# A change to a kernel

A Trainium2 kernel in Tile. Each change is traced through the code before it is run; then its result is given, and at the end why.

## The inputs

From the reference program:

~~~python
kernel_name = 'mk_metaformer_d4_conv_nhwc96_8481a1'
~~~

The reference program's inputs, by name, type and shape:

~~~text
x: float32 [4, 64, 64, 96]
L0_conv_ln_gamma: float32 [96]
L0_conv_ln_beta: float32 [96]
L0_conv_W_in: float32 [96, 4896]
L0_conv_b_in: float32 [4896]
L0_conv_W_out: float32 [96, 96]
L0_conv_b_out: float32 [96]
L0_ffn_W1: float32 [384, 96]
L0_ffn_b1: float32 [384]
L0_ffn_W2: float32 [96, 384]
L0_ffn_b2: float32 [96]
L1_conv_in_proj_w: float32 [384, 96]
L1_conv_conv_w: float32 [192, 1, 3, 3]
L1_conv_conv_b: float32 [192]
L1_conv_x_proj_weight: float32 [4, 38, 192]
L1_conv_dt_projs_weight: float32 [4, 192, 6]
L1_conv_dt_projs_bias: float32 [4, 192]
L1_conv_A_logs: float32 [768, 16]
L1_conv_Ds: float32 [768]
L1_conv_out_norm_w: float32 [192]
L1_conv_out_norm_b: float32 [192]
L1_conv_out_proj_w: float32 [96, 192]
L1_ffn_W1: float32 [384, 96]
L1_ffn_b1: float32 [384]
L1_ffn_W2: float32 [96, 384]
L1_ffn_b2: float32 [96]
L2_conv_in_proj_w: float32 [384, 96]
L2_conv_conv_w: float32 [192, 1, 3, 3]
L2_conv_conv_b: float32 [192]
L2_conv_x_proj_weight: float32 [4, 38, 192]
L2_conv_dt_projs_weight: float32 [4, 192, 6]
L2_conv_dt_projs_bias: float32 [4, 192]
L2_conv_A_logs: float32 [768, 16]
L2_conv_Ds: float32 [768]
L2_conv_out_norm_w: float32 [192]
L2_conv_out_norm_b: float32 [192]
L2_conv_out_proj_w: float32 [96, 192]
L2_ffn_W1: float32 [384, 96]
L2_ffn_b1: float32 [384]
L2_ffn_W2: float32 [96, 384]
L2_ffn_b2: float32 [96]
L3_conv_in_proj_w: float32 [384, 96]
L3_conv_conv_w: float32 [192, 1, 3, 3]
L3_conv_conv_b: float32 [192]
L3_conv_x_proj_w: float32 [4, 38, 192]
L3_conv_dt_w: float32 [4, 192, 6]
L3_conv_dt_b: float32 [4, 192]
L3_conv_A_logs: float32 [768, 16]
L3_conv_Ds: float32 [768]
L3_conv_ln_g: float32 [192]
L3_conv_ln_b: float32 [192]
L3_conv_out_proj_w: float32 [96, 192]
L3_ffn_W1: float32 [384, 96]
L3_ffn_b1: float32 [384]
L3_ffn_W2: float32 [96, 384]
L3_ffn_b2: float32 [96]
~~~

## The kernel

This version passes the check below. Parts that the changes do not touch are left out, as marked.

~~~python
from contextlib import ExitStack
import numpy as np
import concourse.bass as bass
import concourse.tile as tile
from concourse import mybir
from concourse._compat import with_exitstack
from concourse.masks import make_identity
F32 = mybir.dt.float32
F16 = mybir.dt.float16
BF16 = mybir.dt.bfloat16
F8 = mybir.dt.float8e5
AF = mybir.ActivationFunctionType
ALU = mybir.AluOpType
NB = 4
HW = 64
L = HW * HW
C = 96
NS = 16
DI = 192
R = 6
HID = 4 * C
T = 1024
MM = 512
G = MM // 128
NSTRIP = L // MM
SR = MM // HW
NSEG = L // T
PAD = HW + 2
CHUNKS = (((0, 0), (64, 1)), ((64, 0), (0, 1)), ((128, 0), (128, 1)))
NB3 = 96
NC2 = 2 * NS
XPW = NB3 + 2 * R
W_IN = 0
W_OUT = W_IN + 6 * 128
W_CW = W_OUT + 2 * C
W_CB = W_CW + 9 + 6
W_DTB = W_CB + 2
W_AL = W_DTB + 6
W_DS = W_AL + 6 * NS
W_LN = W_DS + 6
W_XP = W_LN + 4
W_SSM = W_XP + 6 * XPW
LG, LQ = C // 32, NS // 4
LT = LG * LQ
L0_GATE = 2 * C
L0_OUT = L0_GATE + C
L0_BIAS = L0_OUT + C
L0_BO = L0_BIAS + 3 * LT + 2 + 3
L0_N = L0_BO + C
F_W2 = HID
F_B1 = F_W2 + 3 * C
F_B2 = F_B1 + 3
F_N = F_B2 + C
class InOrder:
    def __init__(self, tc, engine):
        self.tc, self.engine, self.last = tc, engine, None
    def __getattr__(self, name):
        f = getattr(self.engine, name)
        def call(*a, **k):
            ins = f(*a, **k).ins
            if self.last is not None:
                self.tc.add_manual_dep(
                    ins,
                    self.last,
                    mybir.DependencyInfo(mybir.DependencyClass.NoSync, mybir.DependencyReason.DATA),
                    reason="in order",
                )
            self.last = ins.name
        return call
class Chain:
    def __init__(self, gen, need=False):
        self.gen, self.need, self.done = gen, need, False
@with_exitstack
def metaformer(ctx: ExitStack, tc: tile.TileContext, x, l0_ab, l0_rest, ssm, ffn, out):
    nc = tc.nc
    pe, act, dve, pool, sp = (
        InOrder(tc, e) for e in (nc.tensor, nc.scalar, nc.vector, nc.gpsimd, nc.sync)
    )
    pools = {
        n: ctx.enter_context(tc.tile_pool(name=f"sb{n}", bufs=n)) for n in (1, 2, 3, 4, 5, 6, 13)
    }
    dram = ctx.enter_context(tc.tile_pool(name="dram", bufs=6, space=bass.MemoryType.DRAM))
    pbc = ctx.enter_context(tc.tile_pool(name="pbc", bufs=2, space=bass.MemoryType.PSUM))
    def sb(bufs, tag, shape, dtype=F32):
        return pools[bufs].tile(shape, dtype, tag=tag, name=tag)
    def const(name, shape, dtype=F32):
        return pools[1].tile(shape, dtype, name=name)
    wides = []
    def wide():
        return wides[0].tile([128, T], F32, tag="bc", name="bc")
    banks = {"free": 2, "back": 0, "pool": pbc}
    def bank(name):
        banks["free"] -= 1
        return banks["pool"].tile([128, MM], F32, tag="ps", name=name)
    def release():
        banks["back"] += 1
    def settle():
        banks["free"] += banks["back"]
        banks["back"] = 0
    def exp_and_ln():
        act.preload_act_table_set("natural_log_exp_and_others")
    def pump(chain):
        if chain is None or chain.done:
            return False
        if callable(chain.need):
            if not chain.need():
                return False
        elif chain.need and banks["free"] < 1:
            return False
        try:
            chain.need = next(chain.gen)
        except StopIteration:
            chain.done = True
        return True
    def drain(chain, others=lambda: None, until=lambda: False):
        while chain is not None and not chain.done and not until():
            if not pump(chain):
                others()
            settle()
    exp_and_ln()
    ident = const("ident", [128, 128])
    make_identity(nc, ident)
    twice = const("twice", [128, 128])
# ... lines 124 to 127 left out
    stacked = twice[:, 0:64]
# ... lines 129 to 147 left out
    for layer in range(4):
# ... lines 149 to 159 left out
    class Norm:
        def __init__(self):
            t = sb(13, "norm", [128, 3, G])
            self.v, self.r, self.nm = (t[:, i, :] for i in range(3))
        def measure(self, src, width, e):
            st = sb(5, "st", [128, G, 6])
            mv = sb(5, "mv", [128, G, 2])
# ... lines 167 to 176 left out
        def settle(self):
            act.activation(self.r, self.r, AF.Exp, scale=-0.5)
            yield
            refine(self.r, self.v)
            pool.tensor_tensor(self.nm, self.nm, self.r, ALU.mult)
    def refine(r, v):
        t = sb(5, "t", [128, G])
        pool.tensor_tensor(t, r, r, ALU.mult)
        pool.tensor_tensor(t, t, v, ALU.mult)
        pool.tensor_scalar(t, t, -0.5, 1.5, ALU.mult, ALU.add)
        pool.tensor_tensor(r, r, t, ALU.mult)
    def normalise(dst, src, width, r, nm):
        for g in range(G):
            act.activation(
                dst[:, g, 0:width],
                src[:, g, 0:width],
                AF.Identity,
                bias=nm[:, g : g + 1],
                scale=r[:, g : g + 1],
            )
    def transpose_strip(ps, src, lo, hi):
        for g in range(G):
            pe.transpose(ps[0 : hi - lo, 128 * g : 128 * g + 128], src[:, g, lo:hi], ident)
    def tokens(d, s):
        return d[s * MM : (s + 1) * MM, :].rearrange("(g p) c -> p g c", p=128)
    class Weights:
        def __init__(self, layer):
            self.layer, self.xp = layer, None
            self.w = sb(2, "w", [128, W_XP])
            sp.dma_start(out=self.w, in_=ssm[layer - 1, :, 0:W_XP])
        def derive(self):
            w = self.w
            self.decay = sb(2, "decay", [128, 6 * NS])
            act.activation(self.decay, w[:, W_AL:W_DS], AF.Exp)
            dve.tensor_scalar(self.decay, self.decay, -1.0, None, ALU.mult)
            skip = sb(2, "skip", [128, 3])
            dve.tensor_tensor(skip, w[:, W_DS : W_DS + 3], w[:, W_DS + 3 : W_DS + 6], ALU.add)
            self.skip = sb(2, "skipd", [128, 3, 64])
            for c in range(3):
                dve.tensor_scalar(self.skip[:, c, :], stacked, skip[:, c : c + 1], None, ALU.mult)
        def load_xp(self):
            if self.xp is None:
                self.xp = sb(1, "xp", [128, 6 * XPW])
                sp.dma_start(out=self.xp, in_=ssm[self.layer - 1, :, W_XP:W_SSM])
        def derive_taps(self, some):
            if 0 in some:
                self.lo = sb(1, "tap_lo", [128, 9, 128])
                self.hi = sb(1, "tap_hi", [128, 6, 128])
            for t in some:
                src, dst = (ident, self.lo[:, t, :]) if t < 9 else (twice, self.hi[:, t - 9, :])
                act.activation(dst, src, AF.Copy, scale=self.w[:, W_CW + t : W_CW + t + 1])
    weights = {}
    class Image:
        pass
    def join_orders(im, s, hold):
        yr, yc = hold["in"].pop(s)
        if s + 1 < NSTRIP:
            load_y(im, s + 1, hold)
        cols_a, part_c = hold["cols"]
        yt = sb(2, "yt", [128, G, DI])
        def join(ps, g):
            t0, r0 = 128 * g, SR * s + 2 * g
            o, hi = ps[:, g % 2, 0:128], ps[:, g % 2, 128:DI]
            pe.matmul(o, yr[:, t0 : t0 + 128], ident, start=True, stop=False)
            for r in range(2):
                v = cols_a.rearrange("p (c r) -> p r c", r=HW)[:, r0 + r, :]
                pe.matmul(o[64 * r : 64 * r + 64], v, ident, start=False, stop=True)
            yield
            pe.matmul(hi, yc[:, t0 : t0 + 128], ident[0:64, 0:64], start=True, stop=False)
            for r in range(2):
                for k in range(2):
                    p = slice(64 * k, 64 * k + 64)
                    v = part_c.rearrange("p (c r) -> p r c", r=HW)[p, r0 + r, :]
                    q = 64 * r + 32 * k
                    pe.matmul(
                        hi[q : q + 32], v, ident[p, p], start=False, stop=True, tile_position=(64 * k, q)
                    )
        for pair in range(2):
            ps = bank("y_t")[:, 0 : 2 * DI].rearrange("p (g c) -> p g c", g=2)
            yield from join(ps, 2 * pair)
            yield
            yield from join(ps, 2 * pair + 1)
            yield
            act.copy(yt[:, 2 * pair : 2 * pair + 2, :], ps)
            release()
            yield pair == 0
        yield
# ... lines 264 to 266 left out
    def mixer_out(im, layer, s, hold):
        w = weights[layer].w
        yt, norm = hold.pop(("y", s))
        zl, zh, xr = load_z(im, s)
# ... lines 271 to 293 left out
        ps = bank("out_proj")
# ... lines 295 to 308 left out
    def load_x(im, s):
        xr = sb(2, "xr", [128, G, C])
        sp.dma_start(out=xr, in_=tokens(im.x, s))
        return xr
    def load_y(im, s, hold):
        t = slice(s * MM, (s + 1) * MM)
        yr, yc = sb(3, "pad0", [128, MM]), sb(3, "pad1", [64, MM])
        sp.dma_start(out=yc, in_=im.y[2, 0:64, t])
        sp.dma_start(out=yr[0:64], in_=im.y[0, 0:64, t])
        sp.dma_start(out=yr[64:128], in_=im.y[1, 0:64, t])
        hold["in"][s] = yr, yc
    def load_z(im, s):
        t = slice(s * MM, (s + 1) * MM)
        zl, zh = sb(2, "zl", [128, MM]), sb(2, "zh", [64, MM])
        sp.dma_start(out=zl, in_=im.z[0:128, t])
        sp.dma_start(out=zh, in_=im.z[128:DI, t])
        return zl, zh, load_x(im, s)
    def measure_x(im, s, hold):
        x1 = load_x(im, s)
        yield
        yield
        norm = Norm()
        yield from norm.measure(x1, C, 1e-5)
        hold["x", s] = x1, norm
    def feed_forward(im, layer, s, hold, dst):
        w1, w2, b = ffw[layer]
        x1, norm = hold.pop(("x", s))
# ... lines 336 to 341 left out
        ps = bank("ff_xt")
# ... lines 343 to 367 left out
        ps = bank("ff_y")
# ... lines 369 to 404 left out
        ps = bank("in_xt")
# ... lines 406 to 410 left out
    def project_in(im, layer, s, hold):
        w, xt = weights[layer].w, hold["xt"]
        pads = [sb(3, f"pad{i}", [128, SR + 2, PAD]) for i in range(2)]
        before = hold["pads"].get(s - 1)
        for i, p in enumerate(pads):
# ... lines 416 to 418 left out
            if s == 0:
                pool.memset(p[0:m, 0, :], 0.0)
            if s == NSTRIP - 1:
                pool.memset(p[0:m, SR + 1, :], 0.0)
        hold["pads"][s] = pads
        inner = slice(1, 1 + HW)
        for i, p in enumerate(pads):
            yield True
            ps = bank("in_proj")
            pe.matmul(ps, w[0:C, W_IN + 128 * i : W_IN + 128 * i + 128], xt, start=True, stop=True)
            yield
            v = ps.rearrange("p (h w) -> p h w", w=HW)
            m = 128 if i == 0 else 64
            act.copy(p[0:m, 1 : 1 + SR, inner], v[0:m])
            if i == 1:
                act.copy(p[64:128, 0:SR, inner], v[64:128])
            if before is not None:
                act.copy(before[i][0:m, SR + 1, inner], v[0:m, 0, :])
                act.copy(p[0:m, 0, inner], before[i][0:m, SR, inner])
            release()
        zs = []
        for i, m in ((0, 128), (1, 64)):
            yield True
            o = W_IN + 256 + 128 * i
            ps = bank("z")
            pe.matmul(ps[0:m], w[0:C, o : o + m], xt, start=True, stop=True)
            yield
            z = sb(2, "zl" if i == 0 else "zh", [m, MM])
            act.copy(z, ps[0:m])
            release()
            zs.append(z)
        hold["z"][s] = zs
    def take_in(im, layer, s, hold):
        yield from normalise_in(im, s, hold)
        yield
        yield from project_in(im, layer, s, hold)
    def gate_z(im, s, hold):
        if s < NSTRIP:
            for z in hold["z"][s]:
                act.activation(z, z, AF.Silu)
    def store_z(im, s, hold):
        if s < NSTRIP:
            t = slice(s * MM, (s + 1) * MM)
            for z, a in zip(hold["z"].pop(s), (0, 128)):
                sp.dma_start(out=im.z[a : a + z.shape[0], t], in_=z)
    def convolve(im, layer, s, hold):
        lo, hi = hold["pads"].pop(s)
        taps = weights[layer]
        w = taps.w
        raw = []
        groups = (
            [(taps.lo[:, t, :], lo[:, t // 3 : t // 3 + SR, t % 3 : t % 3 + HW]) for t in range(9)],
            [(taps.hi[:, t, :], hi[:, 0:SR, t : t + HW]) for t in range(3)]
            + [(taps.hi[0:64, 3 + t, :], hi[0:64, 2 : 2 + SR, t : t + HW]) for t in range(3)],
        )
        for i, group in enumerate(groups):
            ps = bank("conv")
            for at, (lhs, rhs) in enumerate(group):
                pe.matmul(ps, lhs, rhs, start=at == 0, stop=at == len(group) - 1)
                yield
            v = sb(1, f"u{i}", [128, MM])
            act.copy(v, ps)
            release()
            yield i == 0
            raw.append(v)
        for i, v in enumerate(raw):
            act.activation(v, v, AF.Silu, bias=w[:, W_CB + i : W_CB + i + 1])
        gate_z(im, s + 1, hold)
        exp_and_ln()
        yield
        yield
        store_z(im, s + 1, hold)
        t = slice(s * MM, (s + 1) * MM)
        cols_a, part_c = hold["cols"]
        sp.dma_start(out=im.u[0, 0:64, t], in_=raw[0][0:64])
        sp.dma_start(out=im.u[1, 0:64, t], in_=raw[0][64:128])
        sp.dma_start(out=im.u[2, 0:64, t], in_=raw[1][0:64])
        for p, src, dst, c0, nc_ in (
            (slice(0, 128), raw[0], cols_a, 0, HW),
            (slice(0, 64), raw[1], part_c, 0, HW // 2),
            (slice(64, 128), raw[1], part_c, HW // 2, HW // 2),
        ):
            pool.tensor_copy(
                dst[p].rearrange("p (c r) -> p r c", r=HW)[:, SR * s : SR * s + SR, :],
                src[p].rearrange("p (r c) -> p r c", c=HW)[:, :, c0 : c0 + nc_],
            )
            if p.start or p.stop == 128:
                yield
        if s == NSTRIP - 1:
            yield
            sp.dma_start(out=im.u[1, 64:128, :], in_=cols_a[0:64])
            sp.dma_start(out=im.u[0, 64:128, :], in_=cols_a[64:128])
            for k in range(2):
                sp.dma_start(
                    out=im.u[2, 64:128, k * L // 2 : (k + 1) * L // 2],
                    in_=part_c[64 * k : 64 * k + 64],
                )
    def between(im, layer, dst=None):
        hold = {"in": {}, "pads": {}, "z": {}}
        new = dram.tile([L, C], F32, tag="x", name="x") if dst is None else dst
        def columns():
            return sb(1, "cols_a", [128, L]), sb(1, "part_c", [128, L // 2])
        def first():
            if layer:
                cols_a, part_c = hold["cols"] = columns()
                sp.dma_start(out=cols_a[0:64], in_=im.y[1, 64:128, :])
                sp.dma_start(out=cols_a[64:128], in_=im.y[0, 64:128, :])
# ... lines 526 to 534 left out
        done = {"y": 0, "x": 0, "end": 0}
        def joins():
            for s in range(NSTRIP):
                yield lambda: done["x"] > s - 2
                yield True
                yield from join_orders(im, s, hold)
                done["y"] += 1
        def mixers():
            for s in range(NSTRIP):
                yield lambda: done["end"] > s - 2 and (layer == 0 or done["y"] > s)
                if layer:
                    yield from mixer_out(im, layer, s, hold)
                else:
                    yield from measure_x(im, s, hold)
                done["x"] += 1
        def feeds():
            for s in range(NSTRIP):
                yield lambda: done["x"] > s
                yield from feed_forward(im, layer, s, hold, new)
                done["end"] += 1
        yield [Chain(f()) for f in (feeds, mixers, joins)[: 3 if layer else 2]]
        if dst is not None:
            return
        def second():
            if layer + 1 not in weights:
                weights[layer + 1] = Weights(layer + 1)
                for _ in range(4):
                    yield
                weights[layer + 1].derive()
                for t in range(0, 15, 3):
                    yield
                    weights[layer + 1].derive_taps(range(t, t + 3))
            im.x = new
            im.u = dram.tile([3, 128, L], F32, tag="u", name="u")
            im.z = dram.tile([DI, L], F32, tag="z", name="z")
            hold["cols"] = columns()
            hold["in"][0] = load_x(im, 0)
            yield
            yield
        yield [Chain(second())]
        done = {"in": 0, "out": 0}
        def takes():
            for s in range(NSTRIP):
                yield lambda: done["out"] > s - 3
                yield from take_in(im, layer + 1, s, hold)
                done["in"] += 1
        def convolves():
            yield lambda: done["in"] > 0
            gate_z(im, 0, hold)
            exp_and_ln()
            yield
            yield
            store_z(im, 0, hold)
            for s in range(NSTRIP):
                yield lambda: done["in"] > min(s + 1, NSTRIP - 1)
                yield True
                yield from convolve(im, layer + 1, s, hold)
                done["out"] += 1
        yield [Chain(f()) for f in (convolves, takes)]
    class Job:
        def __init__(self, rounds, rate=1.4):
            self.rounds, self.rate, self.credit = rounds, rate, 0.0
            self.chains, self.done = [], False
        def step(self):
            self.credit = min(self.credit + self.rate, 3.0)
            while self.credit >= 1 and not self.done:
                self.credit -= 1
                while not self.done and all(c.done for c in self.chains):
                    self.chains = next(self.rounds, None)
                    self.done = self.chains is None
                if self.done:
                    break
                for c in self.chains:
                    pump(c)
        def finish(self):
            while not self.done:
                self.step()
                settle()
    class Item:
        def __init__(self, im, layer, d, seg, chunk):
            self.im, self.layer, self.d, self.seg, self.chunk = im, layer, d, seg, chunk
            self.first, self.last = (seg == 0, seg == NSEG - 1) if d == 0 else (seg == NSEG - 1, seg == 0)
    class Segment:
        pass
    def load_segment(item):
        sg = Segment()
        t = slice(item.seg * T, (item.seg + 1) * T)
        sg.steps = False
        sg.us = [sb(4, "u", [128, T]) for _ in range(3)]
        for c in range(3):
            sp.dma_start(out=sg.us[c], in_=item.im.u[c, :, t])
        weights[item.layer].load_xp()
        sg.bs = sb(2, "bs", [NB3, T], BF16)
        sg.cs = dram.tile([NC2, T], F32, tag="cs", name="cs")
        return sg
    def prepare_segment(item, sg):
        xp = weights[item.layer].xp
        rows = sg.rows = sb(1, "rows", [128, T])
        for k in range(2):
            cols = slice(k * MM, (k + 1) * MM)
            ps = bank("x_proj")
            for c in range(3):
                o = (3 * item.d + c) * XPW
                pe.matmul(
                    ps[0:XPW], xp[:, o : o + XPW], sg.us[c][:, cols], start=c == 0, stop=c == 2
                )
                if c:
                    yield
            bs = sg.bs[:, cols]
            act.copy(rows[0:XPW, cols], ps[0:XPW])
            sg.steps = k == 1
            act.copy(bs[0:32], ps[0:32])
            yield
            rem = rows[64:96, cols]
            dve.tensor_tensor(rem, ps[0:32], bs[0:32], ALU.subtract)
            release()
            yield
            for p in (32, 64):
                act.copy(bs[p : p + 32], rem)
            yield k == 0
        sp.dma_start(out=sg.cs, in_=rows[NC2 : 2 * NC2])
        pool.tensor_tensor(sg.bs[64:96], rows[64:96], sg.bs[64:96], ALU.subtract)
    def prepare_chunk(item):
        w, sg = weights[item.layer].w, item.sg
        i = 3 * item.d + item.chunk
        bias = w[:, W_DTB + i : W_DTB + i + 1]
        f = w[NB3 : NB3 + 2 * R, W_IN + 128 * i : W_IN + 128 * (i + 1)]
        delta, du = sb(2, "delta", [128, T]), sb(2, "du", [128, T])
        for k in range(2):
            cols = slice(k * MM, (k + 1) * MM)
            ps = bank("dt_proj")
            pe.matmul(ps, f, sg.rows[NB3 : NB3 + 2 * R, cols], start=True, stop=True)
            yield
            act.activation(delta[:, cols], ps, AF.Identity, bias=bias)
            release()
            yield k == 0
        act.activation(delta, delta, AF.Softplus)
        exp_and_ln()
        yield
        yield
        pool.tensor_tensor(du, delta, sg.us[item.chunk], ALU.mult)
        item.delta, item.du = delta, du
    def next_segment(items):
        sg = load_segment(items[0])
        for i in items:
            i.sg = sg
        yield
        yield
        yield True
        yield from prepare_segment(items[0], sg)
    def scans(stages, jobs, pac):
        items = [
            Item(im, layer, d, seg if d == 0 else NSEG - 1 - seg, chunk)
            for im, layer in stages
            for d in range(2)
            for seg in range(NSEG)
            for chunk in range(3)
        ]
        at = lambda q: items[q] if 0 <= q < len(items) else None
        sg = load_segment(items[0])
        for i in items[:3]:
            i.sg = sg
        drain(Chain(prepare_segment(items[0], sg), True))
        drain(Chain(prepare_chunk(items[0]), True))
        tiles = [(i, n) for i in items for n in range(NS)]
        last = len(tiles) - 1
        live = {}
        carries = {}
        per = 2 * NSEG * 3
        def start(i):
            if i.first:
                carries[i.chunk] = sb(2, f"carry{i.chunk}", [128, NS])
                pool.memset(carries[i.chunk], 0.0)
            i.carry = carries[i.chunk]
        def c_rows(k):
            i, n = tiles[k]
            c = live[k, "c"] = sb(6, "c", [128, T])
            for half in range(2):
                row = NS * half + n
                sp.dma_start(
                    out=c[64 * half : 64 * half + 64],
                    in_=i.sg.cs[row : row + 1, :].to_broadcast([64, T]),
                )
        def decays(k):
            i, n = tiles[k]
            da = live[k, "da"] = sb(3, "da", [128, T])
            at = (3 * i.d + i.chunk) * NS + n
            act.activation(da, i.delta, AF.Exp, scale=weights[i.layer].decay[:, at : at + 1])
        def b_rows(k):
            i, n = tiles[k]
            b = live[k, "b"] = wide()
            for half in range(2):
                cols = slice(half * MM, (half + 1) * MM)
                pe.matmul(
                    b[:, cols], sel[:, n, :], i.sg.bs[:, cols], start=True, stop=True
                )
        def times_b(k):
            i, n = tiles[k]
            b = live[k, "b"]
            dve.tensor_tensor(b, i.du, b, ALU.mult)
        def scan(k):
            i, n = tiles[k]
            da, b = live.pop((k, "da")), live.pop((k, "b"))
            h = live[k, "h"] = sb(4, "h", [128, T])
            step = slice(None, None, -1 if i.d else 1)
            dve.tensor_tensor_scan(
                h[:, step],
                da[:, step],
                b[:, step],
                initial=i.carry[:, n : n + 1],
# ... lines 745 to 747 left out
        def carry(k):
            i, n = tiles[k]
            if not i.last:
                end = 0 if i.d else T - 1
                act.copy(i.carry[:, n : n + 1], live[k, "h"][:, end : end + 1])
        def times_c(k):
            i, n = tiles[k]
            c = live[k, "c"]
            pool.tensor_tensor(c, live[k, "h"], c, ALU.mult)
        def add_quarters(i, v, lhs, start, stop):
            for k in range(2):
                for j in range(2):
                    p = slice(64 * j, 64 * j + 64)
                    o = 64 * (j ^ k)
                    pe.matmul(
                        i.acc[o : o + 64, j * MM : (j + 1) * MM],
                        lhs[p],
                        v[p, k * MM : (k + 1) * MM],
                        start=start,
                        stop=stop,
                        tile_position=(64 * j, o),
                    )
        def accumulate(k):
            i, n = tiles[k]
            h = live.pop((k, "c"))
            if n == 0:
                i.acc = pac.tile([128, T], F32, tag="acc", name="acc")
                if i.d == 0:
                    add_quarters(i, i.sg.us[i.chunk], weights[i.layer].skip[:, i.chunk, :], True, False)
                else:
                    add_quarters(i, i.yf, stacked, True, False)
            add_quarters(i, h, stacked, False, n == NS - 1)
        def take(i):
            i.y = sb(2, "y", [128, T])
            act.copy(i.y, i.acc)
        def store(i):
            for j in range(2):
                for k in range(2):
                    o = 64 * (j ^ k)
                    t = i.seg * T + k * MM
                    sp.dma_start(
                        out=i.im.y[i.chunk, 64 * j : 64 * j + 64, t : t + MM],
                        in_=i.y[o : o + 64, j * MM : (j + 1) * MM],
                    )
        chain = segment = None
        start(items[0])
        for k in range(2):
            c_rows(k)
            b_rows(k)
        decays(0)
        working = []
        def work():
            while working and working[0].done:
                working.pop(0)
            if working:
                working[0].step()
        half = NS // 2
        for j in range(len(tiles) // 2 + 2):
            q, m = divmod(j, half)
            a, b = 2 * j, 2 * j + 1
            on = b <= last
            if on:
                item = items[q]
                nxt = at(q + 1)
                if m == 0:
                    if q % per == 0:
                        item.im.y = dram.tile([3, 128, L], F32, tag="y", name="y")
                        working += jobs[q // per]
                    if item.chunk == 2:
                        drain(segment, work, lambda: nxt.sg.steps)
                    chain = Chain(prepare_chunk(nxt), True) if nxt is not None else None
                if item.chunk == 1 and m == 2 and at(q + 2) is not None:
                    if q % per == per - 2:
                        for job in jobs[q // per][:1]:
                            while not job.done:
                                work()
                                settle()
                    segment = Chain(next_segment(items[q + 2 : q + 5]))
                if m == 4 and nxt is not None:
                    start(nxt)
                    if nxt.d == 1:
                        nxt.yf = sb(2, "y", [128, T])
                        t = slice(nxt.seg * T, (nxt.seg + 1) * T)
                        sp.dma_start(out=nxt.yf, in_=nxt.im.y[nxt.chunk, :, t])
            def beside(n):
                pump(chain)
                pump(segment)
                if n == 13:
                    drain(chain, work)
                    if item.chunk == 2:
                        drain(segment, work)
                work()
                settle()
            if on:
                decays(b)
            for k in (a - 2, b - 2):
                if 0 <= k <= last:
                    carry(k)
            if a + 2 <= last:
                decays(a + 2)
            if 0 <= b - 2 <= last:
                times_c(b - 2)
                del live[a - 2, "h"], live[b - 2, "h"]
            for k in (a - 4, b - 4):
                if 0 <= k <= last:
                    accumulate(k)
                if k + 6 <= last:
# ... lines 855 to 867 left out
            if b + 2 <= last:
                b_rows(b + 2)
            if m == 1 and q >= 1:
                take(items[q - 1])
                store(items[q - 1])
        while working:
            work()
            settle()
    def gated(images, job, pac):
        blocks = [sb(4, "u", [128, T]) for _ in range(4)] + [sb(2, "w", [128, T])]
        for i, v in enumerate(blocks):
            n = min(T, 3 * LT * 128 - i * T)
            sp.dma_start(out=v[0:C, 0:n], in_=l0_ab[:, i * T : i * T + n])
        rest = blocks[-1][:, 3 * LT * 128 - 4 * T : T]
# ... lines 882 to 884 left out
        def block(kind, i):
            b = kind * LT + i
            return blocks[b // 8][0:C, b % 8 * 128 : b % 8 * 128 + 128]
        def col(i):
            return bias[:, i : i + 1]
        b_out = bias[:, L0_BO - L0_BIAS : L0_N - L0_BIAS]
        class Strip:
            pass
        def load(im, s):
            st = Strip()
            st.im, st.s = im, s
            st.xr = sb(2, "x1", [128, G, C])
            sp.dma_start(out=st.xr, in_=tokens(im.src, s))
            return st
# ... lines 899 to 924 left out
            rows = sb(1, ("rows", "xp")[st.s % 2], [C, 2, MM])
# ... lines 926 to 962 left out
        def finish(st):
            y = sb(6, "c", [C, MM])
            dve.tensor_tensor(y, st.gate, acc[0:C], ALU.mult)
            xr = sb(2, "yt", [128, G, C])
            sp.dma_start(out=xr, in_=tokens(st.im.src, st.s))
            yield
            for g in range(G):
                pool.tensor_tensor(xr[:, g, :], xr[:, g, :], b_out, ALU.add)
            yield True
            ps = bank("l0_out")
            for g in range(G):
                pe.matmul(
                    ps[:, C * g : C * g + C],
                    y[:, 128 * g : 128 * g + 128],
                    rest[0:C, L0_OUT : L0_OUT + C],
                    start=True,
                    stop=True,
                )
            yield
            dve.tensor_tensor(
                xr, xr, ps[:, 0 : G * C].rearrange("p (g c) -> p g c", g=G), ALU.add
            )
            release()
            yield
            sp.dma_start(out=tokens(st.im.x, st.s), in_=xr)
        acc = pac.tile([128, MM], F32, tag="sum", name="sum")
# ... lines 989 to 992 left out
        def project(t):
            st, i = t["st"], t["i"]
            t["ab"] = wide()
            for kind in range(2):
                pe.matmul(
                    t["ab"][:, kind * MM : (kind + 1) * MM], block(kind, i), st.xn, start=True, stop=True
                )
        def recur(t):
            st, i, ab = t["st"], t["i"], t["ab"]
            g = i // LQ
            da = sb(3, "da", [128, T])[:, 0:MM]
            dve.scalar_tensor_tensor(da, ab[:, 0:MM], col(i), st.delta[g], ALU.add, ALU.mult)
            db = ab[:, MM:T]
            dve.scalar_tensor_tensor(db, db, col(LT + i), st.du[g], ALU.add, ALU.mult)
            h = t["h"] = sb(4, "h", [128, T])[:, 0:MM]
            dve.tensor_tensor_scan(
                h, da, db, initial=st.carry[:, i : i + 1], op0=ALU.mult, op1=ALU.add
            )
        def project_c(t):
            t["c"] = pac.tile([128, MM], F32, tag="c", name="c")
            pe.matmul(t["c"], block(2, t["i"]), t["st"].xn, start=True, stop=True)
        def times_c(t):
            st, i, h = t["st"], t["i"], t["h"]
            act.copy(st.carry[:, i : i + 1], h[:, MM - 1 : MM])
            c = sb(6, "c", [128, T])[:, 0:MM]
            act.activation(c, t["c"], AF.Identity, bias=col(2 * LT + i))
            pool.tensor_tensor(c, h, c, ALU.mult)
            t["h"] = c
        def accumulate(three):
            for t in three:
                g, q = divmod(t["i"], LQ)
                pe.matmul(
                    acc[32 * g : 32 * g + 32],
                    fold,
                    t["h"],
                    start=q == 0,
                    stop=q == LQ - 1,
                    tile_position=(0, 32 * g),
                )
        order = [LQ * g + q for q in range(LQ) for g in range(LG)]
        tiles = [(im, s, i) for im, s in strips for i in order]
        made = {}
        current, coming, carry = None, st, None
        def make(k):
# ... lines 1037 to 1040 left out
            if i == 0:
                drain(ahead, help_job)
                current = coming
                if s == 0:
                    carry = sb(2, "l0_carry", [128, LT])
                    pool.memset(carry, 0.0)
                    im.x = dram.tile([L, C], F32, tag="x", name="x")
                current.carry = carry
                ahead = None
                if k // LT + 1 < len(strips):
                    coming = load(*strips[k // LT + 1])
                    ahead = Chain(prepare(coming))
            made[k] = {"st": current, "i": i}
            project(made[k])
        def help_job():
            if job is not None and not job.done:
                job.step()
        make(0)
        for k in range(len(tiles) + 2):
            make(k + 1)
            if k < len(tiles):
                recur(made[k])
            if 0 <= k - 1 < len(tiles):
                project_c(made[k - 1])
                times_c(made[k - 1])
            if k > LG and (k - 2) % LG == LG - 1:
                three = [made.pop(j) for j in range(k - 1 - LG, k - 1)]
                accumulate(three)
                if three[-1]["i"] == LT - 1:
                    drain(ending, help_job)
                    ending = Chain(finish(three[-1]["st"]))
            for c in (ending, ahead, ahead, ahead):
                if c is not None:
                    pump(c)
            if k >= NSTRIP * LT and job is not None:
                job.step()
            settle()
        drain(ending, help_job)
        if job is not None:
            job.finish()
    images = [Image() for _ in range(NB)]
    for i, im in enumerate(images):
        im.src = x[i * L : (i + 1) * L, :]
        im.dst = out[i * L : (i + 1) * L, :]
    with tc.tile_pool(name="pbig", bufs=2, space=bass.MemoryType.PSUM) as wides_pool:
        wides.append(wides_pool)
        with tc.tile_pool(name="pl0", bufs=1, space=bass.MemoryType.PSUM) as pl0:
            gated(images, Job(between(images[0], 0), 2.6), pl0)
        stages = [(im, layer) for layer in range(1, 4) for im in images]
        jobs = []
        for at in range(len(stages)):
            jobs.append([])
            if at + 1 < len(stages):
                im, layer = stages[at + 1]
                jobs[-1].append(Job(between(im, layer - 1), 1.6))
            for im in {10: images[:2], 11: images[2:3]}.get(at, ()):
                jobs[-1].append(Job(between(im, 3, im.dst), 2.6))
        with tc.tile_pool(name="pac", bufs=1, space=bass.MemoryType.PSUM) as pac:
            scans(stages, jobs, pac)
    with tc.tile_pool(name="pend", bufs=6, space=bass.MemoryType.PSUM) as pend:
        banks.update(free=6, back=0, pool=pend)
        Job(between(images[-1], 3, images[-1].dst), 3).finish()
def _layer0(W_in, b_in, W_out, b_out, gamma, beta):
    o = 3 * C
    def tiles(v):
        v = v.reshape(*v.shape[:-2], LG, 32, LQ, 4)
        n = v.ndim
        v = v.transpose(*range(n - 4), n - 4, n - 2, n - 1, n - 3)
        return v.reshape(*v.shape[:-4], LT, 128)
    ab = tiles(W_in[:, o:].reshape(C, 3, C, NS)).reshape(C, 3 * LT * 128)
    rest = np.zeros((128, L0_N), np.float32)
    rest[:C, :L0_GATE] = np.concatenate([W_in[:, i * C : (i + 1) * C] for i in (2, 0)], 1)
    rest[:C, L0_GATE:L0_OUT] = W_in[:, C : 2 * C]
    rest[:C, L0_OUT:L0_BIAS] = W_out
    a = L0_BIAS + 3 * LT
    rest[:, L0_BIAS:a] = tiles(b_in[o:].reshape(3, C, NS)).reshape(3 * LT, 128).T
    rest[:C, a : a + 2] = np.stack([b_in[i * C : (i + 1) * C] for i in (2, 0)], 1)
    a += 2
    rest[:C, a : a + 3] = np.stack([b_in[C : 2 * C], gamma, beta], 1)
    rest[:, L0_BO:L0_N] = b_out
    return np.ascontiguousarray(ab), rest
def _chunks(v):
    v = v.reshape(2, 2, DI, -1)
    v = [np.concatenate([v[:, o, c : c + 64] for c, o in halves], 1) for halves in CHUNKS]
    return np.stack(v, 1).transpose(2, 0, 1, 3)
def _scan(in_w, conv_w, conv_b, xp_w, dt_w, dt_b, A_logs, Ds, ln_w, ln_b, out_w):
    w = np.zeros((128, W_SSM), np.float32)
    twice = np.r_[128:DI, 128:DI]
    xp = np.zeros((128, 2, 3, XPW), np.float32)
    for d in range(2):
        for chunk, halves in enumerate(CHUNKS):
            for k, (ch, order) in enumerate(halves):
                t = xp_w[2 * d + order].T[ch : ch + 64]
                v = xp[64 * k : 64 * k + 64, d, chunk]
                v[:, NS * order : NS * order + NS] = t[:, R : R + NS]
                v[:, NC2 + NS * order : NC2 + NS * order + NS] = t[:, R + NS :]
                v[:, NB3 + R * order : NB3 + R * order + R] = t[:, :R]
    w[:, W_XP:W_SSM] = xp.reshape(128, -1)
    t = in_w.T
    w[:C, W_IN : W_IN + 448] = np.concatenate([t[:, :128], t[:, twice], t[:, DI:]], 1)
    dt = np.zeros((2 * R, 2, 3, 128), np.float32)
    for d in range(2):
        for chunk, halves in enumerate(CHUNKS):
            for k, (ch, order) in enumerate(halves):
                t = dt_w[2 * d + order].T
# ... lines 1146 to 1149 left out
    taps = conv_w.reshape(DI, 9)
# ... lines 1151 to 1160 left out
def _ffn(W1, b1, W2, b2):
    w = np.zeros((128, F_N), np.float32)
    w[:C, :HID] = W1.T
    w[:, F_W2:F_B1] = W2.T.reshape(3, 128, C).transpose(1, 0, 2).reshape(128, -1)
    w[:, F_B1:F_B2] = b1.reshape(3, 128).T
    w[:, F_B2:F_N] = b2
    return w
# ... lines 1168 to 1175 left out
def kernel(**inputs):
# ... lines 1177 to 1192 left out
    args = [nc.dram_tensor(n, a.shape, mybir.dt.from_np(a.dtype), kind="ExternalInput").ap() for n, a in arrays.items()]
    args.append(nc.dram_tensor("out_0", (NB * L, C), F32, kind="ExternalOutput").ap())
# ... lines 1195 to 1199 left out
~~~

## The check

Each version is built for the chip and then run in the instruction-level simulator with its race detector on. The run must end, and the outputs must be finite and agree with the reference within bounds. A version can fail by a data race, a semaphore race, a deadlock, NaN or inf, wrong values, a read of memory that it has not written, or a refusal by the build. The simulator fills memory that was never written with NaN and refuses most reads of bytes that still belong to an earlier tile. Tile gives a tile its slot at its first write; tiles of one tag take their slots in the order in which the code first writes them, while other ready work may be reordered; a deadlock over slots is found when the kernel is built.

## Change 1, to the kernel above

~~~diff
--- before.py
+++ after.py
@@ -51,13 +51,25 @@
 F_B1 = F_W2 + 3 * C
 F_B2 = F_B1 + 3
 F_N = F_B2 + C
+def columns(lhs, rhs, place):
+    n = int(np.prod(rhs.shape[1:])) * (4 if rhs.dtype == F32 else 1)
+    if place is None:
+        return n
+    rows, cols = lhs.shape[0], int(np.prod(lhs.shape[1:]))
+    return n / (max(1, 128 // max(rows, 32)) * max(1, 128 // max(cols, 32)))
+PACE = (2.0, 1600), (2.2, 1800), (2.6, 2000)
 class InOrder:
     def __init__(self, tc, engine):
         self.tc, self.engine, self.last = tc, engine, None
+        self.columns = 0
     def __getattr__(self, name):
         f = getattr(self.engine, name)
         def call(*a, **k):
             ins = f(*a, **k).ins
+            if name == "matmul":
+                self.columns += columns(a[1], a[2], k.get("tile_position"))
+            elif name == "transpose":
+                self.columns += columns(a[1], a[2], None)
             if self.last is not None:
                 self.tc.add_manual_dep(
                     ins,
@@ -220,11 +232,11 @@
                 sp.dma_start(out=self.xp, in_=ssm[self.layer - 1, :, W_XP:W_SSM])
         def derive_taps(self, some):
             if 0 in some:
-                self.lo = sb(1, "tap_lo", [128, 9, 128])
-                self.hi = sb(1, "tap_hi", [128, 6, 128])
+                self.taps = sb(1, "taps", [128, 15, 64])
             for t in some:
-                src, dst = (ident, self.lo[:, t, :]) if t < 9 else (twice, self.hi[:, t - 9, :])
-                act.activation(dst, src, AF.Copy, scale=self.w[:, W_CW + t : W_CW + t + 1])
+                act.activation(
+                    self.taps[:, t, :], stacked, AF.Copy, scale=self.w[:, W_CW + t : W_CW + t + 1]
+                )
     weights = {}
     class Image:
         pass
@@ -463,22 +475,50 @@
                 sp.dma_start(out=im.z[a : a + z.shape[0], t], in_=z)
     def convolve(im, layer, s, hold):
         lo, hi = hold["pads"].pop(s)
-        taps = weights[layer]
-        w = taps.w
+        w, taps = weights[layer].w, weights[layer].taps
         raw = []
-        groups = (
-            [(taps.lo[:, t, :], lo[:, t // 3 : t // 3 + SR, t % 3 : t % 3 + HW]) for t in range(9)],
-            [(taps.hi[:, t, :], hi[:, 0:SR, t : t + HW]) for t in range(3)]
-            + [(taps.hi[0:64, 3 + t, :], hi[0:64, 2 : 2 + SR, t : t + HW]) for t in range(3)],
-        )
-        for i, group in enumerate(groups):
-            ps = bank("conv")
-            for at, (lhs, rhs) in enumerate(group):
-                pe.matmul(ps, lhs, rhs, start=at == 0, stop=at == len(group) - 1)
-                yield
+        half = MM // 2
+        def rows(k, first):
+            return slice(first + SR // 2 * k, first + SR // 2 * (k + 1))
+        def tap_lo(ps, t):
+            for k in range(2):
+                for j in range(2):
+                    p = slice(64 * j, 64 * j + 64)
+                    pe.matmul(
+                        ps[j][64 * k : 64 * k + 64, 0:half],
+                        taps[p, t, :],
+                        lo[p, rows(k, t // 3), t % 3 : t % 3 + HW],
+                        start=t == 0,
+                        stop=t == 8,
+                        tile_position=(64 * j, 64 * k),
+                    )
+        def tap_hi(ps, t):
+            m, first = (128, 0) if t < 3 else (64, 2)
+            for k in range(2):
+                pe.matmul(
+                    ps[0][64 * k : 64 * k + 64, 0:half],
+                    taps[0:m, 9 + t, :],
+                    hi[0:m, rows(k, first), t % 3 : t % 3 + HW],
+                    start=t == 0,
+                    stop=t == 5,
+                    tile_position=(0, 64 * k),
+                )
+        for i, (tap, n) in enumerate(((tap_lo, 9), (tap_hi, 6))):
+            ps = [bank("conv") for _ in range(2 - i)]
+            for t in range(n):
+                tap(ps, t)
+                if t % 2:
+                    yield
+            yield
             v = sb(1, f"u{i}", [128, MM])
-            act.copy(v, ps)
-            release()
+            for j in range(2):
+                for k in range(2):
+                    act.copy(
+                        v[64 * j : 64 * j + 64, half * k : half * (k + 1)],
+                        ps[j if i == 0 else 0][64 * k : 64 * k + 64, 0:half],
+                    )
+            for _ in ps:
+                release()
             yield i == 0
             raw.append(v)
         for i, v in enumerate(raw):
@@ -586,26 +626,41 @@
             yield
             store_z(im, 0, hold)
             for s in range(NSTRIP):
-                yield lambda: done["in"] > min(s + 1, NSTRIP - 1)
-                yield True
+                yield lambda: done["in"] > min(s + 1, NSTRIP - 1) and banks["free"] > 1
                 yield from convolve(im, layer + 1, s, hold)
                 done["out"] += 1
         yield [Chain(f()) for f in (convolves, takes)]
+    load = {"now": 0, "most": 1}
+    def slot():
+        load["now"] = max(0, min(load["now"], 4 * load["most"]) - load["most"])
+    def pumped(chain):
+        before = pe.columns
+        moved = pump(chain)
+        load["now"] += pe.columns - before
+        return moved
     class Job:
-        def __init__(self, rounds, rate=1.4):
-            self.rounds, self.rate, self.credit = rounds, rate, 0.0
+        def __init__(self, rounds, rate, share=0):
+            self.rounds, self.rate, self.share, self.credit = rounds, rate, share, 0.0
             self.chains, self.done = [], False
-        def step(self):
-            self.credit = min(self.credit + self.rate, 3.0)
-            while self.credit >= 1 and not self.done:
+        def step(self, paced=False):
+            if paced:
+                load["most"] = self.share
+            self.credit = min(self.credit + self.rate, 8.0 if paced else 3.0)
+            rounds = 0
+            while self.credit >= 1 and not self.done and rounds < 3:
+                if paced and load["now"] >= load["most"]:
+                    break
                 self.credit -= 1
+                rounds += 1
                 while not self.done and all(c.done for c in self.chains):
                     self.chains = next(self.rounds, None)
                     self.done = self.chains is None
                 if self.done:
                     break
                 for c in self.chains:
-                    pump(c)
+                    if not paced or load["now"] < load["most"]:
+                        pumped(c)
+                self.chains = self.chains[1:] + self.chains[:1]
         def finish(self):
             while not self.done:
                 self.step()
@@ -620,13 +675,19 @@
         sg = Segment()
         t = slice(item.seg * T, (item.seg + 1) * T)
         sg.steps = False
-        sg.us = [sb(4, "u", [128, T]) for _ in range(3)]
-        for c in range(3):
+        sg.us = []
+        def load_u(c):
+            sg.us.append(sb(4, "u", [128, T]))
             sp.dma_start(out=sg.us[c], in_=item.im.u[c, :, t])
+        sg.load_u = load_u
+        load_u(0)
+        load_u(1)
+        return sg
+    def load_rest(item, sg):
+        sg.load_u(2)
         weights[item.layer].load_xp()
         sg.bs = sb(2, "bs", [NB3, T], BF16)
         sg.cs = dram.tile([NC2, T], F32, tag="cs", name="cs")
-        return sg
     def prepare_segment(item, sg):
         xp = weights[item.layer].xp
         rows = sg.rows = sb(1, "rows", [128, T])
@@ -638,8 +699,7 @@
                 pe.matmul(
                     ps[0:XPW], xp[:, o : o + XPW], sg.us[c][:, cols], start=c == 0, stop=c == 2
                 )
-                if c:
-                    yield
+                yield
             bs = sg.bs[:, cols]
             act.copy(rows[0:XPW, cols], ps[0:XPW])
             sg.steps = k == 1
@@ -678,7 +738,9 @@
         sg = load_segment(items[0])
         for i in items:
             i.sg = sg
-        yield
+        for _ in range(4):
+            yield
+        load_rest(items[0], sg)
         yield
         yield True
         yield from prepare_segment(items[0], sg)
@@ -692,6 +754,7 @@
         ]
         at = lambda q: items[q] if 0 <= q < len(items) else None
         sg = load_segment(items[0])
+        load_rest(items[0], sg)
         for i in items[:3]:
             i.sg = sg
         drain(Chain(prepare_segment(items[0], sg), True))
@@ -796,11 +859,11 @@
             b_rows(k)
         decays(0)
         working = []
-        def work():
+        def work(paced=False):
             while working and working[0].done:
                 working.pop(0)
             if working:
-                working[0].step()
+                working[0].step(paced)
         half = NS // 2
         for j in range(len(tiles) // 2 + 2):
             q, m = divmod(j, half)
@@ -813,14 +876,16 @@
                     if q % per == 0:
                         item.im.y = dram.tile([3, 128, L], F32, tag="y", name="y")
                         working += jobs[q // per]
+                    chain = None
+                if m == 2 and nxt is not None:
                     if item.chunk == 2:
                         drain(segment, work, lambda: nxt.sg.steps)
-                    chain = Chain(prepare_chunk(nxt), True) if nxt is not None else None
-                if item.chunk == 1 and m == 2 and at(q + 2) is not None:
+                    chain = Chain(prepare_chunk(nxt), True)
+                if item.chunk == 1 and m == 1 and at(q + 2) is not None:
                     if q % per == per - 2:
                         for job in jobs[q // per][:1]:
                             while not job.done:
-                                work()
+                                job.step()
                                 settle()
                     segment = Chain(next_segment(items[q + 2 : q + 5]))
                 if m == 4 and nxt is not None:
@@ -830,13 +895,14 @@
                         t = slice(nxt.seg * T, (nxt.seg + 1) * T)
                         sp.dma_start(out=nxt.yf, in_=nxt.im.y[nxt.chunk, :, t])
             def beside(n):
-                pump(chain)
-                pump(segment)
+                slot()
+                pumped(chain)
+                pumped(segment)
                 if n == 13:
                     drain(chain, work)
                     if item.chunk == 2:
                         drain(segment, work)
-                work()
+                work(True)
                 settle()
             if on:
                 decays(b)
@@ -1092,9 +1158,9 @@
             jobs.append([])
             if at + 1 < len(stages):
                 im, layer = stages[at + 1]
-                jobs[-1].append(Job(between(im, layer - 1), 1.6))
+                jobs[-1].append(Job(between(im, layer - 1), *PACE[layer > 1]))
             for im in {10: images[:2], 11: images[2:3]}.get(at, ()):
-                jobs[-1].append(Job(between(im, 3, im.dst), 2.6))
+                jobs[-1].append(Job(between(im, 3, im.dst), *PACE[2]))
         with tc.tile_pool(name="pac", bufs=1, space=bass.MemoryType.PSUM) as pac:
             scans(stages, jobs, pac)
     with tc.tile_pool(name="pend", bufs=6, space=bass.MemoryType.PSUM) as pend:
~~~

### Trace

1. Hunks in order.
- `columns`, `PACE` and the counter in `InOrder.call`: build-time bookkeeping on the matmul and transpose arguments.
- `derive_taps`: tags `tap_lo` [128,9,128] and `tap_hi` [128,6,128] become one tag `taps` [128,15,64].
- `convolve`: 64-column tiles, two banks for the low channels, one for the high, and four copies out each.
- `convolves`: its wait now asks for `banks["free"] > 1`.
- `load`, `slot`, `pumped`, `Job.step`: pacing and rotation of chains.
- `load_segment` is split, with `load_rest` taking u tile 2, `xp`, `bs` and `cs`.
- `prepare_segment` yields after each matmul, and `next_segment` yields longer.
- `scans`: the chain is created at m == 2 instead of 0, the segment at m == 1 instead of 2, and `job.step()` replaces `work()`.
- Job rates are taken from `PACE`.

2. Do the new names collide? `between` has its own nested `columns()`, but `call` resolves the module function. `self.columns` is set in `__init__`, so `__getattr__` is not reached for it. `gated` defines its own local `load`, while `slot` and `pumped` see the dictionary of `metaformer`. Every printed `pe.matmul` and `pe.transpose` passes three positional operands, so `a[1]` and `a[2]` exist. The calls in the left-out parts of `mixer_out`, `feed_forward` and `prepare` are not visible.

3. Tap values. The write is `self.taps[:, t, :]` = `stacked` scaled by `w[:, W_CW + t]`. `add_quarters` uses `stacked[p]` for both 64-row halves as an identity, so `stacked` is two identities on top of each other. For t=0..8, rows 64j..64j+63 give the diagonal of channels 64j and up. For t=9..14 the column `W_CW + t` is the one that the old `hi` used. The bytes are 15·64·4 = 3840 against 7680 before, so space shrinks.

4. `tap_lo` by hand. At t=0, j=1, k=1 the stationary operand is `taps[64:128, 0, :]` (64 by 64), the moving one is `lo[64:128, 4:8, 0:64]` (256 columns), and the output is `ps[1][64:128, 0:256]` at tile (64,64). The operand starts agree with the tile. At t=4 the rows are 1+4k to 5+4k. At t=8 they end at 2+8 = 10 = SR+2, inside the pad. Could two row tiles meet in one bank, which the Trainium skill's PSUM page calls a collision? Row tile j writes only `ps[j]`, a separate tile of one full bank, so no.

5. `has_written`. The start matmul for k=0 clears quadrants 0 and 1 of its bank, the one for k=1 clears quadrants 2 and 3. Neither clears the other's bits. Columns 256 to 511 stay unwritten, and the copies read only `0:half`.

6. `tap_hi`. For t<3, 128 rows contract with `taps[0:128, 9+t, :]`. The lower half holds kernel row 0, and the upper half, filled by `act.copy(p[64:128, 0:SR, inner], ...)`, holds kernel row 1. For t=3..5, `hi[0:64, 2+4k : 6+4k]` is kernel row 2, last index 10. The tiles sit at row 0 in both shapes, and k chooses different column tiles. `stop=t == 5` is the sixth tap. The sum equals the old one.

7. Copies out. `v[64j.., 256k..]` takes `ps[j][64k..]` for i=0. For i=1 both j read `ps[0]`, which reproduces the duplicate that `twice` gave and which `raw[1][64:128]` needs. All of `v` is written. ScalarE may read PSUM, and partition shifts by 64 keep aligned starts.

8. Can bank accounting deadlock? The lambda is tested in `pump` immediately before `next`, and `convolve` takes its two banks in that same call, so free goes from 2 to 0. Every other chain that wants a bank then sees free<1. The convolve generator holds no unmet wait until it issues its copies and releases twice. Its next need is True for one bank. While it waits for two, `takes` runs until `done["out"] > s - 3` stops it, and then holds nothing. `convolves` for s needs in > s+1, and takes up to s+2 are allowed, so the two cannot block each other.

9. Does the drain still progress? `drain(chain, work)` calls unpaced `work()` when the chain is refused, and credit grows by at least 2.0 against a cost of 1. A convolve holding both banks therefore finishes. `finish` and the last `while working` are also unpaced.

10. Rotation and partial rounds alter how fast chains move. Do slots depend on old order? Pads (3) for s reuse s-3, whose convolve is finished by the gate. z (2) for s reuses s-2, stored inside convolve s-3 by `store_z(im, s + 1, hold)`. For s from 3 on, the count gates carry this whichever chain is pumped first. Mixers and feeds are gated by `done` as well, though parts of their bodies are left out.

11. The `rows` tag has one slot, and the segment now starts before the chain. Could new `rows` be written ahead of the old one's last read by `dt_proj`? The call sites of `beside` are left out; n==13 suggests two per j. In chunk 1, segment pumps 1 to 4 fall at m=1 and 2, `load_rest` is pump 5 at m=3, `yield True` is pump 6, the three matmuls are pumps 7 to 9 and the copy is pump 10 at m=5. The chain reads k=0 at its first pump in m=2 and k=1 at its third, in m=3.

12. Suppose a convolve holds both banks over that span. The segment also needs a bank. `beside` pumps the chain first, so when banks return at beside t the chain takes one and the segment the other. The chain releases at t+1, `settle` restores it, and the chain reads k=1 at t+2. The segment copies `rows` at t+3. Work jobs cannot take the returned bank before t+2, because `settle` comes after `work(True)`. The old read stays ahead of the new write.

13. The `u` tag has four slots, three held by the current segment. New u0 takes the free one and new u1 takes old u0, last read in chunk 0 at m=2. New u2 needs old u1, read by `accumulate` at n==0, emitted when a-4 is the item's first tile, m=2 of chunk 1. `load_rest` is at m=3, behind it. `prepare_segment` reads `us[2]` and `xp` only after `load_rest`, and the first segment calls it directly.

14. Chain timing. `decays(a + 2)` for the next item occurs at m=7, and the drain at n==13 is at m=6. `nxt.sg` is set on the segment's first pump in chunk 1, before the test at chunk 2, m==2. The early finish at m==1 steps `jobs[..][:1]`, which is `working[0]` then, with chain None and the old segment drained, so no bank is held elsewhere.

15. Could the faster jobs read `im.y` before its last store? Only images[2] at stage 11 is added before `store(items[q - 1])` at m==1. It waits behind two final jobs of stage 10. At a share near 2000 columns these roughly take 100 besides each, after about 250 of 384 for the first job, so they should run well into stage 11. That is an estimate, not a proof.

16. Weighing. No certain fault is found. The riskiest new access is the pair of convolve banks, closed by `banks["free"] > 1` tested just before allocation, with `ps[j]` separating row tiles. Residual doubt lies in the unseen `beside` calls and in the estimate of step 15. The forecast is a pass.

Verdict before the run: it passes the check (chance of passing: 83 in 100).

### Result

The version passed the check. It also gave the right result on a Trainium2 chip.

## Why change 1 passed

A near version failed with a data race:

~~~text
PsumBankConflict: PSUM bank conflict (core 0): PE WRITE(conv_6151) and the earlier PE WRITE(conv_6151) both use PSUM bank 1, partitions 64-95, and nothing orders them: the earlier instruction is PE instruction #1341 and engine PE is only synchronized with PE instructions through #1335. PSUM collision: two Tensor Engine matmuls from different row tiles (stationary operands at SBUF partitions 64 and 0, tiling mode 64x64) write the same PSUM bank quadrant (partitions 64-127 and 64-127) without ordering. The PE array runs different row tiles of one tiling mode concurrently; on trn2 this is NRT error 1004 (PSUM_COLLISION) at 4 or more fp32 columns per matmul and silently wrong sums at 1-2 columns [cut]
~~~

From that version to this one (the hunks that bear on the fault; 2 others are left out):

~~~diff
--- before.py
+++ after.py
@@ -484,12 +484,12 @@
             for k in range(2):
                 for j in range(2):
-                    p, o = slice(64 * j, 64 * j + 64), 64 * (j ^ k)
+                    p = slice(64 * j, 64 * j + 64)
                     pe.matmul(
-                        ps[o : o + 64, half * k : half * (k + 1)],
+                        ps[j][64 * k : 64 * k + 64, 0:half],
                         taps[p, t, :],
                         lo[p, rows(k, t // 3), t % 3 : t % 3 + HW],
                         start=t == 0,
                         stop=t == 8,
-                        tile_position=(64 * j, o),
+                        tile_position=(64 * j, 64 * k),
                     )
         def tap_hi(ps, t):
@@ -505,5 +505,5 @@
                 )
         for i, (tap, n) in enumerate(((tap_lo, 9), (tap_hi, 6))):
-            ps = bank("conv")
+            ps = [bank("conv") for _ in range(2 - i)]
             for t in range(n):
                 tap(ps, t)
@@ -631,6 +627,5 @@
             store_z(im, 0, hold)
             for s in range(NSTRIP):
-                yield lambda: done["in"] > min(s + 1, NSTRIP - 1)
-                yield True
+                yield lambda: done["in"] > min(s + 1, NSTRIP - 1) and banks["free"] > 1
                 yield from convolve(im, layer + 1, s, hold)
                 done["out"] += 1
~~~

The easiest place to break was the four-matmul body of `tap_lo`. The row tile is set by `taps[p, t, :]`, starting at partition 0 or 64. The PSUM page of the Trainium skill and the message state the same rule: different row tiles of one tiling mode must not write one bank and quadrant unordered.

The near version used one bank and `o = 64 * (j ^ k)`. Both (j=0, k=1) and (j=1, k=0) gave o = 64. Their column halves differed, but the bank and partitions 64-127 were the same. The message names row tiles 64 and 0, mode 64x64, writing partitions 64-127. That most likely is this pair, as the message gives no j or k; the mirror pair at o = 0 has the same flaw.

Here `ps = [bank("conv") for _ in range(2 - i)]` gives two banks for the low taps, and `ps[j][64 * k : 64 * k + 64, 0:half]` ties each row tile to its own bank. The two k writes of one j share a row tile and use different column tiles. Taking both banks in one step is safe because `banks["free"] > 1` is tested immediately before. The simulator and chip runs passed; that the near version would fail on a chip is not run, though the skill reports error 1004 for this conflict.

The trace in hindsight. The forecast was right, and step 4 decided it, with step 8 covering the two-bank allocation. Step 6 is false in "last index 10": at k=1 the slice is 6:10, so the last row is 9. Step 15 is false in "Only images[2] at stage 11": `images[:2]` puts images[1], scanned in stage 9, into stage 10's jobs at m == 0, also before its last store at m == 1, and also behind two jobs. Steps 11 and 12 rest on unseen `beside` calls, and step 15 on an estimate. The passing runs settle those doubts for this schedule, not for other rates.

To carry over. When a full matmul is split into row and column tiles, list bank and quadrants for every pair with different row starts; disjoint columns of one bank do not separate them, while one bank per row tile does.
